# A change to a kernel

A Trainium2 kernel in raw Bass. Each change is traced through the code before it is run; then its result is given, and at the end why.

## The inputs

From the reference program:

~~~python
kernel_name = 'mk_pixart_resid_d1_seqx_r2_c351b1'
~~~

The reference program's inputs, by name, type and shape:

~~~text
x: float32 [8, 512, 512]
ctx_1024: float32 [8, 512, 512]
condB_pt: float32 [8]
_lenS2: int32 [8]
L0_xcond_W_a: float32 [512, 512]
L0_xcond_W_c: float32 [512, 1024]
L0_ffn_slot_init: float32 [64, 512]
L0_ffn_w1: float32 [1024, 256]
L0_ffn_b1: float32 [256]
L0_ffn_w2: float32 [256, 64]
L0_ffn_b2: float32 [64]
L0_ffn_tau: float32 [1]
L0_ffn_Wih: float32 [1536, 512]
L0_ffn_Whh: float32 [1536, 512]
L0_ffn_bih: float32 [1536]
L0_ffn_bhh: float32 [1536]
L0_ffn_wq: float32 [512, 128]
L0_ffn_bq: float32 [128]
L0_ffn_wk: float32 [512, 128]
L0_ffn_bk: float32 [128]
L0_ffn_wv: float32 [512, 512]
L0_ffn_bv: float32 [512]
L0_ffn_ln_g: float32 [512]
L0_ffn_ln_b: float32 [512]
L0_ffn_wvp: float32 [512, 512]
L0_ffn_bvp: float32 [512]
L0_ffn_wo: float32 [512, 512]
L0_ffn_bo: float32 [512]
~~~

## The kernel

This version passes the check below. Parts that the changes do not touch are left out, as marked.

~~~python
from contextlib import ExitStack
import concourse.bass as bass
from concourse import mybir
import numpy as np
F32, F32R, I32 = mybir.dt.float32, mybir.dt.float32r, mybir.dt.int32
ALU, ACT, AX = mybir.AluOpType, mybir.ActivationFunctionType, mybir.AxisListType
P = 128
NB, T, D = 8, 512, 512
KC = D // P
TPB = T // P
NT = NB * TPB
NPAIR = NB // 2
NS, TOPK = 64, 8
DQ, DH = D // 4, D // 2
HC = DH // P
GC = 3 * KC
# ... lines 17 to 19 left out
UNI, WS = WIN, WIN + 2
WG = 3
NG = -(-NB // WG)
WP = WG * WS
MASKED = 1.0e30
EPS = 1e-5
VECS = (("b1", HC), ("bih", GC), ("bhh", GC), ("bq", 1), ("bk", 1), ("ln_g", KC), ("ln_b", KC), ("bvp", KC), ("b2", 1), ("tau", 1))
SLOTS = NB * NS
# ... lines 28 to 37 stand in the diff
OWN_ROW, OWN_RZ, OWN_N, OWN_RZ_TURNED, OWN_N_TURNED = 1, 2, 3, 4, 5
W1_STEP = [[TPB * (b + 1) + n for n in range(2 * HC)] for b in range(NB)]
GELU_STEP = [TPB * b + 7 for b in range(NB)]
LOGIT_STEP = [TPB * b + 8 for b in range(NB)]
TOPK_STEP = [TPB * b + 9 for b in range(NB)]
SLOT_STEP = [TPB * b + 12 for b in range(NB)]
BIAS_STEP, GATES_STEP = 1, 1
WARM = 9
# ... lines 46 to 57 left out
def program(nc, d):
# ... lines 59 to 64 left out
    def place(name, shape, dt, where):
        size = int(np.prod(shape[1:])) * 4
        at = cursor[where]
        cursor[where] = -(-(at + size) // 32) * 32
        return nc.alloc_sbuf_tensor_at(name, shape, dt, offset=at)
    region("x", base)
    X = place("X", [P, NT, 2, XW], F32, "x")
    region("early_x", base + 4 * 2 * XW * 4)
    WaT = place("WaT", [P, KC, D], F32, "early_x")
# ... lines 74 to 94 left out
    region("b1", cursor["x"])
    WihT = place("WihT", [P, KC, 3 * D], F32, "b1")
    region("b7", cursor["x"])
    W_lo = place("W_lo", [P, KC, 3 * D], F32R, "b7")
    Wv = place("Wv", [P, KC, D], F32, "b1")
    Wq = place("Wq", [P, KC, DQ], F32, "b1")
    Wk = place("Wk", [P, KC, DQ], F32, "b1")
    bvr = place("bvr", [P, D], F32, "b1")
# ... lines 103 to 105 left out
    region("b6", cursor["b1"])
    high_piece(0, 0, "b1")
    high_piece(0, 2, "b1")
# ... lines 109 to 121 left out
    a2_start = max(cursor["a1"], cursor["b1"])
# ... lines 123 to 129 left out
    h1T = place("h1T", [P, HC, T], F32, "a2")
    w1_hi = place("w1_hi", [P, KC, DH], F32R, "a2")
    w1_lo = place("w1_lo", [P, KC, DH], F32R, "a2")
# ... lines 133 to 138 left out
    nc_at = {"xhT": a2_start, "siT_hi": a2_start + 2 * KC * T * 4, "xh": early_end - 2 * D * 4, "h1T": early_end, "w1": early_end + HC * T * 4,
             "xT": early_end + HC * T * 4 + 2 * KC * DH * 4}
    region("early", a2_start)
    Wc2_raw = place("Wc2_raw", [P, KC, D], F32, "early")
    w1_raw = place("w1_raw", [P, KC, DH], F32, "early")
    w1b = place("w1b", [P, KC, DH], F32, "early")
    encw = place("encw", [WP, NG, D], F32, "early")
    encWT_lo = place("encWT_lo", [P, KC, NG * WP], F32R, "early")
    w2_raw = place("w2_raw", [P, HC, NS], F32, "early")
    assert cursor["early"] <= early_end
    region("early2", at_of("h1T"))
    region("early4", at_of("w1"))
# ... lines 151 to 165 left out
    region("b8", at_of("w1"))
# ... lines 167 to 206 left out
    ghT = place("ghT", [P, GC, NS], F32, "keep")
# ... lines 208 to 211 left out
    ones = place("ones", [P, P], F32, "keep")
# ... lines 213 to 217 left out
    A2 = place("A2", [P, 2, TPB, 2 * NS], F32, "keep")
    slotT = place("slotT", [P, KC, NS], F32, "keep")
    w2s = place("w2s", [P, HC, NS], F32, "keep")
# ... lines 221 to 239 left out
    lgs, lsub, kept = (place(n, [P, TPB, NS], F32, "keep") for n in ("lgs", "lsub", "kept"))
    ksum, krec, kr = small("ksum", TPB), small("krec", TPB), small("kr", TPB)
    den, rden, sin = small("den", 1), small("rden", 1), small("sin", HALF)
    b2s = small("b2s", 1)
    hb, slotmean, itau, brz = small("hb", HC), small("slotmean", KC), small("itau", 1), small("brz", GC)
    wsum, wneg = small("wsum", KC), small("wneg", KC)
# ... lines 246 to 249 left out
    b1, bih, bhh, bq, bk, lng, lnb, bvp, b2, tau = (vecs[:, a:a + n] for a, (_, n) in zip(starts, VECS))
    def early(name, cols, dt=F32, rows=P):
        return place(name, [rows, cols], dt, "early2")
    WIN0 = 2 + 2 * NG + TPB
    win = early("win", WIN0 + NB + WS + NB)
    geo = win[0:WP, 0:2 + NG]
    lrow = win[:, 2 + NG:2 + NG + TPB]
    pw = win[:, 2 + NG + TPB:2 + 2 * NG + TPB]
    pall, jrow = win[:, WIN0:WIN0 + NB], win[:, WIN0 + NB:WIN0 + NB + WS]
    leni = win[:, WIN0 + NB + WS:].bitcast(I32)
    wast, wsi, wsf, widx = (early(n, NG, t) for n, t in (("wast", F32), ("wsi", I32), ("wsf", F32), ("widx", F32)))
    wcl, rowi, gw = early("wcl", NG), early("rowi", NG, I32), early("gw", NG)
    gall = early("gall", TPB * NB)
# ... lines 263 to 268 stand in the diff
    EW_hi = place("EW_hi", [WP, NG, D], F32R, "ew")
    EW_lo = place("EW_lo", [WP, NG, D], F32R, "ew")
    region("ew2", cursor["ew"])
    encWT_hi = place("encWT_hi", [P, KC, NG * WP], F32R, "ew2")
    region("ew3", persist_start)
    encf = place("encf", [P, TPB, P], F32, "ew3")
    region("ew", cursor["ew3"])
    region("ew", cursor["ew"])
    ridx = place("ridx", [P, NB * WS], F32, "ew")
    assert cursor["ew"] <= persist_start + NPAIR * TPB * P * 4 + KC * SLOTS * 4
    assert cursor["ew2"] <= persist_start + NPAIR * TPB * P * 4 + KC * SLOTS * 4 + GC * NS * 4
# ... lines 280 to 293 left out
    BANK = 512
    psum = ctx.enter_context(nc.psum_tensor("psum", [P, 8 * BANK], F32))
    banks = [psum[:, i * BANK:(i + 1) * BANK] for i in range(8)]
    H0, H1, trX, SI = banks[4:]
    HB = (H0, H1)
    LGT, LG = H1[:, 0:HT], H1[:, HT:]
    RING, TURN = (banks[2], banks[3], banks[1]), banks[0]
    ROWS31 = banks[1]
    RINGS = (RING, (H0, H1, SI))
    RUN_GATES = (0, 2, 1)
    SB, ATB, VB, YB = banks[2], (H0, H0, banks[2], banks[2]), (banks[3], banks[6], banks[3], banks[6]), (H1, SI, banks[3], SI)
    SVB = (banks[6], banks[3], banks[6], banks[3])
    YT = (banks[0], banks[1], banks[1], banks[1])
    OB2 = ((banks[0], H0), (banks[2], H1), (banks[1], SI), (banks[6], banks[3]))
# ... lines 308 to 321 left out
    SC = BANK - HALF - WS
    OA, OB = (banks[0], banks[2]), (banks[1], banks[3])
    OUT = [psum[:, (2 * w + 1) * BANK - HALF:(2 * w + 1) * BANK + HALF] for w in range(2)]
    AT = [OB[w][0:WP, HALF:HALF + P] for w in range(2)]
    def tile_x(t):
        return X[:, t, :, 0:HALF]
    def halves(a):
        return a.rearrange("p (h n) -> p h n", h=2)
    def dev_of(t):
        return X[:, t, 0, HALF + 1:HALF + 2]
    sems = {}
    def S(name):
        if name not in sems:
            sems[name] = ctx.enter_context(nc.semaphore("s_" + name))
        return sems[name]
    def bc(ap, n, axis):
        shape = list(ap.shape)
        return ap.unsqueeze(axis).broadcast_to(shape[:axis] + [n] + shape[axis:])
# ... lines 340 to 350 left out
    ENC_COLS = KC * NG // ENC_BANKS * WP
# ... lines 352 to 357 left out
    def turned_of(dst, b):
        return dst[:, :, b * NS:(b + 1) * NS].rearrange("p (h k) s -> p k h s", h=2)
    def two(bank):
        return bank[:, 0:HALF].rearrange("p (k h s) -> p k h s", k=2, h=2)
# ... lines 362 to 364 left out
    def chunks(name, lo=0, n=KC):
        return d[name][lo * P:(lo + n) * P, :].rearrange("(c p) n -> p c n", p=P)
    block = ctx.enter_context(nc.Block())
    @block.sync
    def _(sp):
        def x_load(t):
            sp.dma_start(tile_x(t), x_v[:, t, :, :]).then_inc(S(f"x_in{t % 4}"), 16)
        def xT_load(t):
            sp.dma_start(xT[:, t % 4, :, :], xT_v[:, :, t * P:(t + 1) * P]).then_inc(S(f"xT_in{t % 4}"), 16)
        sp.dma_start(win[:, :], d["win"]).then_inc(S("in_win"), 16)
        for k in range(KC):
# ... lines 376 to 388 stand in the diff
        f = sp.value_load(flag[0:1, 0:1], min_val=0, max_val=NB)
        with sp.If(f > 0):
            with sp.Fori(0, NB * KC) as i:
                sp.wait_ge(S("u_read"), i + 1)
                b, c = i // KC, i % KC
                src = d["enc"].rearrange("(b l p) (c n) -> p b c l n", p=P, l=TPB, c=KC)
                sp.dma_start(encf[:, :, :], src[:, bass.ds(b, 1), bass.ds(c, 1), :, :]).then_inc(S("u_in"), 16)
        def tile_loads(t):
            if t == 4:
                sp.wait_ge(S("pre"), G_DONE + KC)
            if t == 7:
                sp.wait_ge(S("pre"), EW_DONE + NG)
            if t == 11:
                sp.wait_ge(S("wp"), KC)
            if t == 19:
                sp.wait_ge(S("own"), OWN_N)
            sp.wait_ge(S("ag1"), t - 3)
            x_load(t)
            sp.wait_ge(S("hl"), t - 3)
# ... lines 408 to 410 left out
        sp.wait_ge(S("ew"), NG)
        for bb in range(WG):
            for k, part in enumerate((EW_hi, EW_hi, EW_lo)):
                lo = bb if bb else WG
                n = -(-(NB - lo) // WG)
                sp.dma_start(EW3[k * WS:(k + 1) * WS, lo:lo + WG * (n - 1) + 1:WG, :].bitcast(F32),
# ... lines 417 to 419 left out
        sp.wait_ge(S("cx"), NT)
        for c in range(KC):
            part = slice(3 * c * P, 3 * (c + 1) * P)
            sp.dma_start(WihT[:, :, part], chunks("WihT")[:, :, part]).then_inc(S(f"in_wih_then_out{c}"), 16)
        sp.dma_start(Wq[:, :, :], chunks("wq")).then_inc(S("in_qk"), 16)
        sp.dma_start(Wk[:, :, :], chunks("wk")).then_inc(S("in_qk"), 16)
        sp.dma_start(Wv[:, :, :], chunks("wv")).then_inc(S("in_v"), 16)
        sp.dma_start(bvr[:, :], d["bv"].broadcast_to([P, D])).then_inc(S("in_v"), 16)
        sp.wait_ge(S("lg"), 2 * NB)
        sp.dma_start(blockmask[:, :], d["blockmask"]).then_inc(S("in_v"), 16)
        for t in range(NT):
            sp.wait_ge(S("op" if by_pool(t) else "o"), of_its_kind(t))
            sp.dma_start(o_v[:, out_tile(t), :], ost[t % OST][:, :]).then_inc(stored(t)[0], 16)
        for t in range(NT - OST, NT):
            sp.wait_ge(*stored(t))
    @block.gpsimd
    def _(pool):
        done = [0]
        def link(ins):
            done[0] += 1
            ins.then_inc(S("scale"), 1)
            pool.wait_ge(S("scale"), done[0])
        pool.memset(ones[:, :], 1.0).then_inc(S("const"), 1)
        link(pool.memset(ident[:, :], 0.0))
# ... lines 444 to 449 stand in the diff
        pool.wait_ge(S("rowi"), 1)
        for g in range(NG):
            pool.indirect_dma_start(encw[:, g, :], None, d["enc"],
                                    bass.IndirectOffsetOnAxis(ap=rowi[0:WP, g:g + 1], axis=0)).then_inc(S("encw"), 16)
        def keys(b):
            at = slice(b * WS, (b + 1) * WS)
            pool.tensor_copy(GW_hi[:, :, 0:WS], G_hi[:, :, at]).then_inc(S("keys"), 1)
            pool.tensor_copy(GW_lo[:, :, 0:WS], G_lo[:, :, at]).then_inc(S("keys"), 1)
        def scales1(t, n=2):
# ... lines 459 to 461 left out
            link(pool.tensor_scalar(ve1[:, 0:n], mr1[:, c, 1], EPS, None, ALU.add))
            link(pool.tensor_tensor(rr1[:, c], ve1[:, 0:n], neghalf[:, 0:n], ALU.pow))
            pool.tensor_tensor(sd1[:, c], ve1[:, 0:n], rr1[:, c], ALU.mult).then_inc(S("sd1"), 1)
# ... lines 465 to 468 left out
        def residual(r):
            pool.wait_ge(S("th"), r + 1)
            pool.tensor_tensor(tile_x(r), tile_x(r), halves(th[:, :]), ALU.add).then_inc(S("x2"), 1)
        def scales2(r):
            pool.wait_ge(S("ag2"), r + 1)
            wait(pool, S("ms2"), r)
            link(pool.tensor_scalar(ve2[:, :], mr2[:, 1:2], EPS, None, ALU.add))
# ... lines 476 to 478 left out
            pool.tensor_scalar(nm2[:, :], mr2[:, 0:1], r2all[:, r:r + 1], -1.0, ALU.mult, ALU.mult).then_inc(S("nm2"), 1)
            link(pool.tensor_tensor(mr2[:, 1:2], ve2[:, :], r2all[:, r:r + 1], ALU.mult))
            pool.tensor_copy(X[:, r, :, HALF:XW], bc(mr2[:, :], 2, 1)).then_inc(S("ms2"), 1)
# ... lines 482 to 496 left out
        for n, k in enumerate(SPLIT_WP):
            pool.wait_ge(S("wa"), 2 * n + 1)
            pool.tensor_tensor(Wvp_lo[:, n, :], WvpT[:, k, :], Wvp_hi[:, n, :].bitcast(F32), ALU.subtract).then_inc(S("wcs"), 1)
            pool.wait_ge(S("wa"), 2 * n + 2)
            pool.tensor_tensor(Wo_lo[:, n, :], Wo[:, k, :], Wo_hi[:, n, :].bitcast(F32), ALU.subtract).then_inc(S("wcs"), 1)
        pool.wait_ge(S("in_misc"), 16 * 4)
        pool.tensor_copy(bvz[:, :, 0:1], bvp.unsqueeze(2)).then_inc(S("wcs"), 1)
# ... lines 504 to 520 left out
        def to_slots(c):
            pool.wait_ge(S("gn"), c + 1)
            wait(pool, S("snt"), c - 1)
            pool.tensor_tensor(gd[:, c % 2, :].rearrange("p (b s) -> p b s", s=NS), bc(slotT[:, c, :], NB, 1),
                               gn[:, c % 2, :].rearrange("p (b s) -> p b s", s=NS), ALU.subtract).then_inc(S("gd"), 1)
# ... lines 526 to 540 left out
        def scales_y(g):
            pool.wait_ge(S("agb"), g + 1)
            link(pool.tensor_scalar(veb[:, :], mrb[:, 1:2], EPS, None, ALU.add))
# ... lines 544 to 551 left out
        def out(n):
            t = out_tile(n)
            pool.wait_ge(S("oa"), of_its_kind(n))
            pool.tensor_tensor(halves(ost[n % OST][:, :]), halves(ost[n % OST][:, :]), tile_x(t), ALU.add).then_inc(S("op"), 1)
# ... lines 556 to 583 left out
    def _(v):
        count = {}
        def link(ins, name):
            count[name] = count.get(name, 0) + 1
            ins.then_inc(S(name), 1)
            v.wait_ge(S(name), count[name])
# ... lines 590 to 600 left out
        link(v.tensor_scalar(widx[0:WP, :], wsf[0:WP, :], geo[:, 0:1], None, ALU.add), "win")
        link(v.tensor_scalar(wcl[0:WP, :], widx[0:WP, :], float(T - 1), None, ALU.min), "win")
        v.tensor_tensor(rowi[0:WP, :], wcl[0:WP, :], geo[:, 2:2 + NG], ALU.add).then_inc(S("rowi"), 1)
        link(v.tensor_tensor(wast[0:WP, :], widx[0:WP, :], pw[0:WP, :], ALU.subtract), "win")
        v.tensor_tensor(wcl[0:WP, :], wast[0:WP, :], wast[0:WP, :], ALU.mult).then_inc(S("dist"), 1)
        for c in range(TPB):
            link(v.tensor_scalar(gall[:, c * NB:(c + 1) * NB], pall[:, :], lrow[:, c:c + 1], None, ALU.subtract), "win")
        link(v.tensor_tensor(gall[:, :], gall[:, :], gall[:, :], ALU.mult), "win")
        v.tensor_copy(gall[:, :], gall[:, :]).then_inc(S("dist"), 1)
        link(v.tensor_copy(lenf[:, :], leni), "win")
        link(v.tensor_scalar(rast[:, :], pall, REACH, 0.0, ALU.subtract, ALU.max), "win")
        link(v.tensor_scalar(rsi[:, :], rast[:, :], float(T - 1), None, ALU.min), "win")
        link(v.tensor_copy(rsf[:, :], rsi[:, :]), "win")
        link(v.scalar_tensor_tensor(rend[:, :], pall, REACH, lenf[:, :], ALU.add, ALU.min), "win")
        link(v.tensor_scalar(rend[:, :], rend[:, :], float(T - 1), None, ALU.min), "win")
        r3 = lambda a: a.rearrange("p (b j) -> p b j", b=NB)
        link(v.tensor_tensor(r3(ridx[:, :]), bc(rsf[:, :], WS, 2), bc(jrow[:, :], NB, 1), ALU.add), "win")
# ... lines 618 to 626 stand in the diff
        link(v.tensor_scalar(r3(madd[:, :])[:, :, UNI:UNI + 1], bc(anyv[:, :], 1, 2), -MASKED, None, ALU.mult), "win")
        link(v.tensor_reduce(flagf[:, :], anyv[:, :], AX.X, ALU.add), "win")
# ... lines 629 to 639 stand in the diff
                link(v.tensor_copy(bank_windows(encWT_hi, 0), banks[0][:, 0:ENC_COLS]), "encWT")
            else:
                v.wait_ge(S("wa"), HI_ENC + j)
            v.tensor_tensor(bank_windows(encWT_lo, j), banks[j][:, 0:ENC_COLS], bank_windows(encWT_hi, j).bitcast(F32),
                            ALU.subtract).then_inc(S("encWT"), 1)
        def low_key_weights(k):
            v.wait_ge(S("wa"), HI_WA + k + 1)
            v.scalar_tensor_tensor(WaT_lo[:, k, :], WaT[:, k, :], wneg[:, k:k + 1], WaT_hi[:, k, :].bitcast(F32),
                                   ALU.add, ALU.subtract).then_inc(S("encWT"), 1)
        windows(0)
        low_key_weights(0)
# ... lines 651 to 658 stand in the diff
            v.wait_ge(S("encWT"), ALL_PARTS)
            v.sem_inc(S("u_out"), 1)
            with v.Fori(0, NB * KC) as i:
                v.wait_ge(S("u_mm"), i + 1)
                col = (bass.ds(i % KC, 1), bass.ds((i // KC) * WS + UNI, 1))
                v.tensor_copy(encWT_hi[:, col[0], col[1]], bc(banks[1][:, 0:1], 1, 1)).then_inc(S("u_out"), 1)
                v.wait_ge(S("u_out"), 2 * i + 2)
                v.tensor_tensor(encWT_lo[:, col[0], col[1]], bc(banks[1][:, 0:1], 1, 1), encWT_hi[:, col[0], col[1]].bitcast(F32),
                                ALU.subtract).then_inc(S("u_out"), 1)
                v.wait_ge(S("u_out"), 2 * i + 3)
        v.wait_ge(S("in_wc2"), 16)
        link(v.tensor_tensor(wcs[:, :], Wc2_raw[:, 0, :], Wc2_raw[:, 1, :], ALU.add), "rt")
        link(v.tensor_tensor(wcs[:, :], wcs[:, :], Wc2_raw[:, 2, :], ALU.add), "rt")
        v.tensor_tensor(wcs[:, :], wcs[:, :], Wc2_raw[:, 3, :], ALU.add).then_inc(S("v_prep"), 1)
        for k in range(KC):
            v.wait_ge(S("wa"), HI_WC1 + k + 1)
            v.tensor_tensor(Wc1T_lo[:, k, :], Wc1T[:, k, :], Wc1T_hi[:, k, :].bitcast(F32), ALU.subtract).then_inc(S("v_prep"), 1)
        def low_x(t):
            v.wait_ge(S("hh"), t + 1)
            v.tensor_tensor(hT_lo[:, t, :, :], xT[:, t, :, :], hT_hi[:, t, :, :].bitcast(F32), ALU.subtract).then_inc(S("hl"), 1)
        for c in range(KC):
            v.wait_ge(S("pre"), G_DONE + c + 1)
            src = banks[c][:, 0:NB * WS]
            v.wait_ge(S("wa"), HI_G + c + 1)
            v.tensor_tensor(G_lo[:, c, :], src, G_hi[:, c, :].bitcast(F32), ALU.subtract).then_inc(S("g_lo"), 1)
        v.wait_ge(S("pre"), WM_DONE)
        for k in range(KC):
            v.tensor_tensor(Wc2_raw[:, k, :], Wc2_raw[:, k, :], banks[7], ALU.add).then_inc(S("split"), 1)
        low_x(0)
        for k in range(KC):
            v.wait_ge(S("wa"), HI_GW + k + 1)
            v.tensor_tensor(GW_lo[:, k, WS:], Wc2_raw[:, k, :], GW_hi[:, k, WS:].bitcast(F32), ALU.subtract).then_inc(S("split"), 1)
        def low_values(g):
            v.wait_ge(S("wa"), HI_EW + g + 1)
            v.scalar_tensor_tensor(EW_lo[:, g, :], banks[4 + g][0:WP, :], gw[0:WP, g:g + 1],
                                   EW_hi[:, g, :].bitcast(F32), ALU.mult, ALU.subtract).then_inc(S("ew"), 1)
# ... lines 695 to 699 left out
        g3 = lambda a: a.rearrange("p (j s) -> p j s", s=NS)
        b3 = lambda a: a.rearrange("p (b s) -> p b s", s=NS)
        def gate_in(c, gate):
# ... lines 703 to 705 left out
            v.tensor_tensor(b3(dst[:, c % 2, :]), b3(RINGS[c % 2][gate]),
                            bc(ghT[:, gate * KC + c, :], NB, 1), ALU.add).then_inc(S(name), 1)
        def candidate_own(c):
            v.wait_ge(S("gr"), c + 1)
            link(v.scalar_tensor_tensor(b3(gn[:, c % 2, :]), b3(gr[:, c % 2, :]), 1.0, bc(ghT[:, 2 * KC + c, :], NB, 1),
                                        ALU.add, ALU.mult), "zl")
        def candidate_in(c):
            v.wait_ge(S("gi"), gate_done(c, 2))
            v.tensor_tensor(gn[:, c % 2, :], RINGS[c % 2][2], gn[:, c % 2, :], ALU.add).then_inc(S("gn_in"), 1)
        def new_slots(c):
# ... lines 716 to 718 left out
            link(v.scalar_tensor_tensor(gz[:, w, :], gz[:, w, :], 1.0, gd[:, w, :], ALU.add, ALU.mult), "zl")
            v.scalar_tensor_tensor(SnT[:, c, :], gz[:, w, :], 0.5, gn[:, w, :], ALU.mult, ALU.add).then_inc(S("snt"), 1)
        def high_piece_of(n):
# ... lines 722 to 727 left out
            if n == 4:
                v.wait_ge(S("w1"), 4 * NB)
# ... lines 730 to 733 left out
        def extras(s):
            if s == 0:
                link(v.scalar_tensor_tensor(itau[:, :], tau, -1.0, tau, ALU.mult, ALU.max), "rt")
                link(v.tensor_scalar(itau[:, :], itau[:, :], 0.1, None, ALU.add), "rt")
                link(v.reciprocal(itau[:, :], itau[:, :]), "rt")
                link(v.tensor_scalar(w2s[:, :, :], w2_raw[:, :, :], itau[:, :], None, ALU.mult), "rt")
                link(v.tensor_scalar(b2s[:, :], b2, itau[:, :], None, ALU.mult), "rt")
                link(v.tensor_tensor(brz[:, 0:2 * KC], bih[:, 0:2 * KC], bhh[:, 0:2 * KC], ALU.add), "rt")
                link(v.tensor_copy(brz[:, 2 * KC:], bhh[:, 2 * KC:]), "rt")
            if s == 1:
# ... lines 744 to 749 stand in the diff
            if s == GATES_STEP + 2:
                for g in range(WG):
                    v.wait_ge(S(f"ew3_{g}"), 16 * 3)
                v.wait_ge(S("own"), OWN_RZ)
                v.tensor_copy(ghs[:, 0:KC, :], SI.rearrange("p (c n) -> p c n", c=KC)).then_inc(S("ghs"), 1)
            if s == GATES_STEP + 3:
                v.wait_ge(S("own"), OWN_N)
                v.tensor_copy(ghs[:, KC:, :], H1[:, 0:HALF].rearrange("p (c n) -> p c n", n=P)).then_inc(S("ghs"), 1)
            if s == GATES_STEP + 4:
                v.wait_ge(S("own"), OWN_RZ_TURNED)
                v.tensor_tensor(ghT[:, 0:2 * KC, :].rearrange("p (g c) s -> p g c s", g=2),
                                SI.rearrange("p (c g s) -> p g c s", c=KC, g=2),
                                bc(brz[:, 0:2 * KC].rearrange("p (g c) -> p g c", g=2), NS, 3), ALU.add).then_inc(S("gh"), 1)
            if s == GATES_STEP + 6:
                v.wait_ge(S("own"), OWN_N_TURNED)
                link(v.tensor_tensor(ghT[:, 2 * KC:, :].rearrange("p (h c) s -> p h c s", h=2),
                                     SI[:, 0:HALF].rearrange("p (c h s) -> p h c s", h=2, s=NS),
                                     bc(brz[:, 2 * KC:].rearrange("p (h c) -> p h c", h=2), NS, 3), ALU.add), "rt")
                v.tensor_scalar(ghT[:, 2 * KC:, :], ghT[:, 2 * KC:, :], 0.5, None, ALU.mult).then_inc(S("gh"), 1)
# ... lines 769 to 774 left out
        def scores_max(s):
            v.wait_ge(S("sc"), s + 1)
            b = s // TPB
            link(v.tensor_tensor_reduce(scm[:, :], OA[s % 2][:, SC:SC + WS], madd[:, b * WS:(b + 1) * WS], 1.0, -3.0e38,
                                        ALU.add, ALU.max, rowmax[:, :]), "soft")
            v.wait_ge(S("sd1"), s // 2 + 1)
            v.tensor_scalar(nmr[:, :], rowmax[:, :], rr1[:, s % 4:s % 4 + 1], -1.0, ALU.mult, ALU.mult).then_inc(S("nmr"), 1)
# ... lines 782 to 786 left out
        def weights_of(s):
            v.wait_ge(S("ex"), s + 1)
            link(v.reciprocal(erec[:, :], esum[:, :]), "soft")
            link(v.tensor_scalar(ev[:, :], erec[:, :], sd1[:, s % 4:s % 4 + 1], None, ALU.mult), "soft")
            wait(v, S("at"), s)
            st = stack[:, :].rearrange("p (a n) -> p a n", a=3)
            link(v.tensor_scalar(st[:, 0:3:2, :].bitcast(F32R), bc(e[:, :], 2, 1), ev[:, :], None, ALU.mult), "soft")
            v.scalar_tensor_tensor(st[:, 1, :], e[:, :], ev[:, :], st[:, 0, :], ALU.mult, ALU.subtract).then_inc(S("al"), 1)
        def logits_out(b):
            v.wait_ge(S("lg"), 2 * b + 2)
            v.tensor_copy(lgs[:, :, :].rearrange("p (h j) s -> p j h s", h=2),
                          LG.rearrange("p (j h s) -> p j h s", h=2, s=NS)).then_inc(S("lgs"), 1)
        def topk(b, part):
# ... lines 800 to 803 left out
            if part == 1:
                v.wait_ge(S("m8"), TPB * (b + 1))
                v.tensor_tensor(lsub[:, :, :], lgs[:, :, :], bc(m8[:, :, 0], NS, 2), ALU.subtract).then_inc(S("ls"), 1)
                for q in range(TPB):
                    v.match_replace(kept[:, q, :], m8[:, q, :], lgs[:, q, :], -3.0e38).then_inc(S("mr"), 1)
            if part == 2:
# ... lines 810 to 812 left out
                link(v.scalar_tensor_tensor(kept[:, :, :], kept[:, :, :], -2.9e38, lsub[:, :, :], ALU.is_lt, ALU.mult), "top")
                link(v.tensor_reduce(ksum[:, :], kept[:, :, :], AX.X, ALU.add), "top")
                link(v.reciprocal(krec[:, :], ksum[:, :]), "top")
                v.wait_ge(S("rs2"), TPB * (b + 1))
                link(v.tensor_tensor(kr[:, :], krec[:, :], r2all[:, TPB * b:TPB * (b + 1)], ALU.mult), "top")
# ... lines 818 to 820 left out
                v.tensor_tensor(A2[:, b // 2 % 2, :, par * NS:(par + 1) * NS], kept[:, :, :], bc(kr[:, :], NS, 2),
                                ALU.mult).then_inc(S("a2"), 1)
        def slot_inputs(b):
            v.wait_ge(S("si"), b + 1)
            link(v.tensor_scalar(den[:, :], SI[:, HALF + 1:XW], 1e-8, None, ALU.add), "top")
            link(v.reciprocal(rden[:, :], den[:, :]), "top")
            wait(v, S("st"), b)
            v.tensor_scalar(sin[:, :], SI[:, 0:HALF], SI[:, HALF:HALF + 1], rden[:, :],
                            ALU.subtract, ALU.mult).then_inc(S("sin"), 1)
        def offset_row(c):
            v.wait_ge(S("wp"), KC)
            v.wait_ge(S("bp"), c + 1)
            v.scalar_tensor_tensor(rows[:, :], Wp[:, c, :], lnb[:, c:c + 1], rows[:, :], ALU.mult, ALU.add).then_inc(S("bp"), 1)
# ... lines 834 to 913 left out
        def scores(lo, hi):
            v.wait_ge(S("ss"), 1)
            link(v.scalar_tensor_tensor(sc[:, lo:hi, :], s3(SB)[:, lo:hi, :], float(DQ) ** -0.5,
                                        bc(blockmask[:, :], hi - lo, 1), ALU.mult, ALU.add), "soft")
            v.tensor_reduce(nmax4[:, lo:hi], sc[:, lo:hi, :], AX.X, ALU.max, negate=True).then_inc(S("smx"), 1)
        def weights(lo, hi):
            v.wait_ge(S("sex"), hi)
            link(v.reciprocal(arec4[:, lo:hi], asum4[:, lo:hi]), "soft")
            v.tensor_tensor(at[:, lo:hi, :], at[:, lo:hi, :], bc(arec4[:, lo:hi], P, 2), ALU.mult).then_inc(S("satt"), 1)
# ... lines 923 to 925 left out
        def values(g):
            v.wait_ge(S("v"), g + 1)
            v.tensor_tensor(V[:, g, :], VB[g], bvr[:, :], ALU.add).then_inc(S("vs"), 1)
# ... lines 929 to 932 left out
        def norm_y(g):
            v.wait_ge(S("rsb"), g + 1)
            wait(v, S("ytr"), g - 1)
            v.tensor_scalar(yn[:, g % 2, :], YB[g], mrb[:, 0:1], mrb[:, 1:2], ALU.subtract, ALU.mult).then_inc(S("yn"), 1)
# ... lines 937 to 946 left out
        def slot_values(g):
# ... lines 948 to 951 left out
            v.tensor_tensor(SV[g % 2][:, :], SVB[g], rows[:, :], ALU.add).then_inc(S("sv"), 1)
        def out(n):
# ... lines 954 to 957 left out
            v.scalar_tensor_tensor(halves(ost[n % OST][:, :]), halves(out_banks(n // 2)[n % 2]), dev_of(t), tile_x(t),
                                   ALU.mult, ALU.add).then_inc(S("o"), 1)
# ... lines 960 to 1011 left out
    def _(act):
        done = [0]
        def link(ins):
            done[0] += 1
            ins.then_inc(S("act_prep"), 1)
            act.wait_ge(S("act_prep"), done[0])
# ... lines 1018 to 1021 left out
        act.wait_ge(S("const"), 2)
        for dst, src in ((slotT[:, :, :], chunks("slotT")), (w2_raw[:, :, :], chunks("w2", 0, HC)),
                         (vecs[:, :], d["vecs"]),
                         (bpr, d["bo"])):
            act.dma_start(dst, src).then_inc(S("in_misc"), 16)
# ... lines 1027 to 1030 left out
        for n, k in enumerate(SPLIT_WP):
            act.wait_ge(S(f"in_wo{k}"), 32)
            act.copy(Wvp_hi[:, n, :], WvpT[:, k, :]).then_inc(S("wa"), 1)
            act.copy(Wo_hi[:, n, :], Wo[:, k, :]).then_inc(S("wa"), 1)
        act.wait_ge(S("in_wa"), 16)
        for c in range(2):
            link(act.activation(junk[:, :], WaT[:, c, :], ACT.Identity, accum_out=wsum[:, c:c + 1]))
        act.wait_ge(S("v_prep"), SUMS_DONE)
        link(act.mul(wneg[:, :], wsum[:, :], -1.0 / D))
        for c in range(KC):
            act.activation(WaT_hi[:, c, :], WaT[:, c, :], ACT.Identity, bias=wneg[:, c:c + 1]).then_inc(S("wa"), 1)
        for j in range(1, ENC_BANKS):
            act.wait_ge(S("encT"), j + 1)
            act.copy(bank_windows(encWT_hi, j), banks[j][:, 0:ENC_COLS]).then_inc(S("wa"), 1)
        for c in range(KC):
            act.wait_ge(S("wp_mm"), c + 1)
            act.copy(Wp[:, c, :], banks[4 + c]).then_inc(S("wp"), 1)
        act.wait_ge(S("in_wc1"), 16)
        for k in range(KC):
            act.copy(Wc1T_hi[:, k, :], Wc1T[:, k, :]).then_inc(S("wa"), 1)
        def high_x(t):
            act.wait_ge(S(f"xT_in{t % 4}"), 16 * (t // 4 + 1))
            wait(act, S("gwd"), t - 1)
            act.copy(hT_hi[:, t % 2, :, :], xT[:, t % 4, :, :]).then_inc(S("hh"), 1)
# ... lines 1055 to 1062 left out
        def high_xh(r):
# ... lines 1064 to 1067 left out
            wait(act, S("w1"), 4 * (b - 1) + 2 * h + 2 if b else 0)
            dst = slice(r % TPB * P, r % TPB * P + P)
            bank = ROWS31 if r == NT - 1 else trX
            act.copy(xhT_hi[:, :, dst], bank.rearrange("p (c n) -> p c n", c=KC)).then_inc(S("xhh"), 1)
# ... lines 1072 to 1076 left out
        def turned_weights(s):
            act.wait_ge(S("at"), s + 1)
            wait(act, S("cx"), s)
            act.copy(aTs[0:WP, :], AT[s % 2]).then_inc(S("as"), 1)
        def norm2(r):
            act.wait_ge(S("nm2"), r + 1)
            if r == NT - 1:
                act.wait_ge(S("x2"), NT)
            else:
                wait(act, S("t2"), r)
            act.activation(halves((th if r == NT - 1 else xh)[:, :]), tile_x(r), ACT.Identity, bias=nm2[:, :], scale=r2all[:, r:r + 1]).then_inc(S("xn"), 1)
        def tanh_of(s):
            act.wait_ge(S("cx"), s + 1)
            wait(act, S("x2"), s)
# ... lines 1091 to 1096 stand in the diff
                               bias=hb[:, o:o + 1]).then_inc(S("ge"), 1)
        def logits_biased(b):
            act.wait_ge(S("lg"), 2 * b + 1)
            act.activation(lgT[:, :], LGT, ACT.Identity, bias=b2s[:, :]).then_inc(S("lgb"), 1)
        def turned_slots(b, bank):
            act.wait_ge(S("st"), b + 1)
            act.copy(turned_of(siT_hi, b), two(bank)).then_inc(S("siv"), 1)
        def turned_alpha(b, bank):
            act.wait_ge(S("tt"), b // 2 + 1)
            act.copy(alT[:, b // 2 * TPB:(b // 2 + 1) * TPB, :], bank.rearrange("p (q n) -> p q n", q=TPB)).then_inc(S("te"), 1)
# ... lines 1107 to 1112 left out
        def step(s):
# ... lines 1114 to 1120 left out
                exp_of(s)
            if live(s - 2):
                norm2(s - 2)
            for b in range(NB):
                if SLOT_STEP[b] + TPB == s:
                    turned_slots(b, trX)
            if live(s - 1):
# ... lines 1128 to 1133 stand in the diff
                if TOPK_STEP[b] + 1 == s:
                    exp_top(b)
            if s in GELU_STEP:
                gelu(GELU_STEP.index(s), 0)
                if s < NT - 1:
                    gelu(GELU_STEP.index(s), 1)
            if s in SCALE_STEP:
                scaled_Wp(SCALE_STEP.index(s))
        high_x(0)
        high_x(1)
        for c in range(KC):
            act.wait_ge(S("pre"), G_DONE + c + 1)
            act.copy(G_hi[:, c, :], banks[c][:, 0:NB * WS]).then_inc(S("wa"), 1)
        for k in range(KC):
            act.wait_ge(S("split"), k + 1)
            act.copy(GW_hi[:, k, WS:], Wc2_raw[:, k, :]).then_inc(S("wa"), 1)
        act.wait_ge(S("first_row"), 1)
        for g in range(NG):
# ... lines 1152 to 1156 left out
            act.wait_ge(S("pre"), EW_DONE + g + 1)
            act.activation(EW_hi[:, g, :], banks[4 + g][0:WP, :], ACT.Identity, scale=gw[0:WP, g:g + 1]).then_inc(S("wa"), 1)
# ... lines 1159 to 1174 left out
        def high_piece_of(n):
            c, gate = PIECES[n]
            act.wait_ge(S(f"in_wih_then_out{c}"), 16)
            act.wait_ge(S("w1"), 4 * NB)
            act.copy(W_hi[c, gate][:, :, :], WihT[:, :, w_piece(c, gate)]).then_inc(S("vhi"), 1)
# ... lines 1180 to 1187 left out
        act.copy(rows[:, :], trX).then_inc(S("te"), 1)
# ... lines 1189 to 1192 left out
        def high_weight(high, full):
            act.copy(high, full).then_inc(S("vhi"), 1)
        def high_slots(c):
            act.wait_ge(S("snt"), c + 1)
            act.wait_ge(S("gi"), S_FREE[c])
            act.copy(S_hi[c], SnT[:, c, :]).then_inc(S("parts"), 1)
# ... lines 1199 to 1221 left out
        def high_Wp(c):
            act.wait_ge(S("snt"), KC - 1)
            act.wait_ge(S("wp"), KC + c + 1)
            act.copy(Wp_hi[c][:, :], Wp[:, c, :]).then_inc(S("wp"), 1)
        def key():
            act.wait_ge(S("qk"), 1)
            act.activation(kT[:, :], banks[1], ACT.Identity, bias=bk[:, :]).then_inc(S("qkT"), 1)
        def query():
            act.wait_ge(S("qk"), 2)
            act.activation(qT[:, :], banks[0], ACT.Identity, bias=bq[:, :]).then_inc(S("qkT"), 1)
# ... lines 1232 to 1236 left out
        def high_y(g):
            act.wait_ge(S("ytr"), g + 1)
            wait(act, S("sv_mm"), g - 1)
            act.copy(ynT_hi[:, g % 2, :, :], YT[g].rearrange("p (c n) -> p c n", c=KC)).then_inc(S("yhi"), 1)
        def high_slot_values(g):
            act.wait_ge(S("sv"), SV_DONE[g])
            act.copy(SV_hi[g][:, :], SV[g % 2][:, :]).then_inc(S("sv_hi"), 1)
        def high_alpha(g):
# ... lines 1245 to 1249 left out
            act.copy(al_hi[:, g % 2, :, :], alT[:, TPB * g:TPB * (g + 1), :]).then_inc(S("al_hi"), 1)
# ... lines 1251 to 1284 left out
        high_slot_values(3)
        scaled_out(23)
        scaled_out(27)
        scaled_out(31)
    @block.tensor
    def _(pe):
        pe.wait_ge(S("const"), 1)
        for _ in range(WARM):
# ... lines 1293 to 1299 stand in the diff
                j, at = n * ENC_BANKS // (KC * NG), n % (KC * NG // ENC_BANKS) * WP
                last = pe.transpose(banks[j][:, at:at + WP], encw[:, g, c * P:(c + 1) * P], ident[0:WP, 0:WP])
                if at + WP == KC * NG // ENC_BANKS * WP:
                    last.then_inc(S("encT"), 1)
        for k in range(KC):
            pe.wait_ge(S(f"in_wo{k}"), 32)
            if k in SPLIT_WP:
                n = SPLIT_WP.index(k)
                pe.wait_ge(S("wcs"), 2 * n + 2)
            for c in range(KC):
                at_c = slice(c * P, (c + 1) * P)
                if k in SPLIT_WP:
                    last = mm3(pe, banks[4 + c], Wvp_hi[:, n, at_c], Wvp_lo[:, n, at_c], Wo_hi[:, n, :], Wo_lo[:, n, :],
                               False, k == KC - 1)
                else:
                    last = pe.matmul(banks[4 + c], WvpT[:, k, at_c], Wo[:, k, :], start=k == 0, stop=False)
                if k == KC - 1:
# ... lines 1317 to 1329 stand in the diff
        with pe.If(f > 0):
            pe.wait_ge(S("encWT"), ALL_PARTS)
            pe.sem_inc(S("u_read"), 1)
            with pe.Fori(0, NB * KC) as i:
                pe.wait_ge(S("u_in"), 16 * i + 16)
                pe.wait_ge(S("u_out"), 2 * i + 1)
                for l in range(TPB):
                    last = pe.matmul(banks[1][:, 0:1], encf[:, l, :], gall[:, bass.ds(l * NB + i // KC, 1)],
                                     start=l == 0, stop=l == TPB - 1)
                last.then_inc(S("u_mm"), 1)
                pe.wait_ge(S("u_mm"), i + 1)
                pe.sem_inc(S("u_read"), 1)
            pe.wait_ge(S("u_out"), 2 * NB * KC + 1)
        for k in range(KC):
            pe.wait_ge(S("encWT"), LOW_WA[k])
            for c in range(KC):
# ... lines 1346 to 1353 stand in the diff
                if k == KC - 1:
                    last.then_inc(S("pre"), 1)
        pe.wait_ge(S("v_prep"), CHUNKS_DONE)
        pe.wait_ge(S("wp"), KC)
        pe.matmul(banks[7], cmean[:, :], wcs[:, :], start=True, stop=True).then_inc(S("pre"), 1)
        for g in range(NG):
            at_g = slice(g * WP, (g + 1) * WP)
            for k in range(KC):
                pe.wait_ge(S("v_prep"), LOW_WC1 + k + 1)
                last = mm3(pe, banks[4 + g][0:WP, :], encWT_hi[:, k, at_g], encWT_lo[:, k, at_g],
                           Wc1T_hi[:, k, :], Wc1T_lo[:, k, :], k == 0, k == KC - 1)
            last.then_inc(S("pre"), 1)
        def extras(s):
            if s == GATES_STEP:
                pe.wait_ge(S("in_whh"), 16)
                for k in range(KC):
                    for h in range(2):
                        last = pe.matmul(SI[h * NS:(h + 1) * NS, :], slotT[:, k, :], WhhT[:, k, h * D:(h + 1) * D],
# ... lines 1372 to 1377 stand in the diff
                                         WhhT[:, k, 2 * D + h * HALF:2 * D + (h + 1) * HALF], start=k == 0, stop=k == KC - 1)
                last.then_inc(S("own"), 1)
            if s == GATES_STEP + 3:
                pe.wait_ge(S("ghs"), 1)
                for c in range(KC):
                    last = pe.transpose(SI[:, c * P:(c + 1) * P], ghs[:, c, :], ident[:, :])
                last.then_inc(S("own"), 1)
            if s == GATES_STEP + 5:
                pe.wait_ge(S("ghs"), 2)
                pe.wait_ge(S("gh"), 1)
                for c in range(KC // 2):
                    last = pe.transpose(SI[:, c * P:(c + 1) * P], ghs[:, KC + c, :], ident[:, :])
                last.then_inc(S("own"), 1)
        def bias_row():
            pe.wait_ge(S("wcs"), BVZ_DONE)
            pe.wait_ge(S("ew"), 1)
# ... lines 1394 to 1399 stand in the diff
            if lo == 0:
                if n == 0:
                    pe.wait_ge(S("siv"), NB)
                    pe.wait_ge(S("th"), NT)
                if n == 1:
                    pe.wait_ge(S("xl"), NT)
                if (c, gate) == (1, 1):
                    pe.wait_ge(S("lgs"), NB)
# ... lines 1408 to 1416 left out
        def first_layer(s, part):
            for b in range(NB):
                if s in W1_STEP[b]:
                    n = W1_STEP[b].index(s)
                    h, o = n // HC, n % HC
# ... lines 1422 to 1433 left out
                    if part:
                        last.then_inc(S("w1"), 1)
        def logits(b):
            pe.wait_ge(S("ge"), 4 * (b + 1))
            wait(pe, S("lgs"), b)
            for o in range(HC):
                for h in range(2):
                    last = pe.matmul(LGT[h * NS:(h + 1) * NS, :], w2s[:, o, :], h1T[:, o, h * HT:(h + 1) * HT],
                                     start=o == 0, stop=o == HC - 1)
# ... lines 1443 to 1448 left out
        def slot_sums(b, lo=0, hi=TPB):
# ... lines 1450 to 1454 left out
            for q in range(lo, hi):
                al = A2[:, b // 2 % 2, q, b % 2 * NS:(b % 2 + 1) * NS]
                for h in range(2):
                    last = pe.matmul(SI[h * NS:(h + 1) * NS, 0:XW], al, X[:, TPB * b + q, h, :], start=q == 0, stop=q == TPB - 1)
# ... lines 1459 to 1484 left out
        def score(s):
# ... lines 1486 to 1490 left out
            for c in range(KC):
                last = mm3(pe, OA[s % 2][:, SC:], hi[:, c, :], lo[:, c, :], GW_hi[:, c, 0:WS + HALF], GW_lo[:, c, 0:WS + HALF],
                    c == 0, c == KC - 1)
            last.then_inc(S("sc"), 1)
        def right_half(s):
            hi, lo = hT_hi[:, s % 2, :, :], hT_lo[:, s % 2, :, :]
            for c in range(KC):
                last = mm3(pe, OB[s % 2][:, 0:HALF], hi[:, c, :], lo[:, c, :], GW_hi[:, c, WS + HALF:], GW_lo[:, c, WS + HALF:],
# ... lines 1499 to 1504 left out
        def context(s):
# ... lines 1506 to 1510 left out
            for n, out in enumerate((OA[s % 2][:, BANK - HALF:], OB[s % 2][:, 0:HALF])):
                last = pe.matmul(out, aTs[0:WP, :], EW3[0:WP, s // TPB, n * HALF:(n + 1) * HALF], start=False,
                                 stop=True, skip_group_check=True)
            last.then_inc(S("cx"), 1)
        def step(s):
# ... lines 1516 to 1521 left out
            if s == BIAS_STEP:
# ... lines 1523 to 1574 left out
        pe.matmul(trX, ones[:, :], rows[:, :], start=True, stop=True).then_inc(S("bp_all"), 1)
# ... lines 1576 to 1600 left out
        def queries(lo, hi):
            product_of((Wq_hi, Wq_lo), banks[0], 0, lo, hi)
        def keys(lo, hi):
            product_of((Wk_hi, Wk_lo), banks[1], 1, lo, hi)
# ... lines 1605 to 1661 left out
        def outs(m):
# ... lines 1663 to 1682 left out
            for n, (w, mv) in enumerate(((w_hi, SV_hi), (w_lo, SV_hi), (w_hi, SV_lo))):
                for par in range(2):
                    at_b = slice(par * NS, (par + 1) * NS)
# ... lines 1686 to 1740 left out
def kernel(x, ctx_1024, condB_pt, _lenS2, L0_xcond_W_a, L0_xcond_W_c, L0_ffn_slot_init, L0_ffn_w1, L0_ffn_b1,
# ... lines 1742 to 1756 left out
    batch = _np.minimum(WG * _np.arange(NG)[None, :] + (rows // WS)[:, None], NB - 1)
    geo = _np.concatenate([(rows % WS)[:, None], (rows % WS == UNI)[:, None], T * batch], axis=1)
    half = _np.arange(P) // NS
    data = {
        "x": _np.asarray(x).reshape(NB * T, D), "xT": turned(_np.asarray(x).reshape(NB * T, D)), "enc": _np.asarray(ctx_1024).reshape(NB * T, D),
        "WaT": turned(L0_xcond_W_a), "WcT": turned(L0_xcond_W_c),
        "slotT": turned(L0_ffn_slot_init), "w1": L0_ffn_w1, "w2": L0_ffn_w2,         "WihT": turned(_np.asarray(L0_ffn_Wih).reshape(3, KC, P, D).transpose(1, 0, 2, 3).reshape(3 * D, D)), "WhhT": turned(L0_ffn_Whh), "wq": L0_ffn_wq,
# ... lines 1764 to 1784 left out
~~~

## The check

Each version is built for the chip and then run in the instruction-level simulator with its race detector on. The run must end, and the outputs must be finite and agree with the reference within bounds. A version can fail by a data race, a semaphore race, a deadlock, NaN or inf, wrong values, a read of memory that it has not written, or a refusal by the build. The simulator fills memory that was never written with NaN and refuses most reads of bytes that still belong to an earlier tile. The race detector takes semaphore waits and drains, with what follows from them, as order. Queue order serves between TensorE's matmuls and transposes, except in the row-tile case below; on another engine it does not order a compute instruction's write after an earlier compute instruction's read, whatever the distance. It also counts as data races, when nothing orders them, two engines on one PSUM bank and 32-partition quadrant, reads included; two matmuls from different row tiles of one tiling mode into one bank and quadrant; and two Pool instructions in which different Q7 cores both read or both write the same 16 partitions, the cores being counted from each operand's start partition. A wait on an engine's compute instruction covers its earlier compute instructions. Most reads of SBUF or PSUM bytes last written under another tensor's name are refused, padding included.

## Change 1, to the kernel above

~~~diff
--- before.py
+++ after.py
@@ -28,10 +28,11 @@
 HALF = D // 2
 XW = HALF + 2
 HT = T // 2
-HB_DONE, G_DONE, WM_DONE, EW_DONE = 1, 1, KC + 2, KC + 2
+G_DONE, WM_DONE, EW_DONE = 0, KC + 1, KC + 1
 HI_WA, HI_ENC, HI_WC1, HI_G, HI_GW, HI_EW = 4, 4 + KC, 6 + KC, 6 + 2 * KC, 6 + 3 * KC, 6 + 4 * KC
 BVZ_DONE, LOW_WP = 5, 5
-SUMS_DONE, MEAN_DONE, CHUNKS_DONE, LOW_WC1 = 2, 3, 4, 4
+SUMS_DONE, CHUNKS_DONE, LOW_WC1, SLOT_MEAN_DONE = 2, 3, 3, 4 + KC
+HB_PARTS, HB_DONE, HI_HB, HB_SUM = KC + 2 + NG, KC + 3 + NG, 7 + 4 * KC + NG, 2
 SPLIT_WP = (2, 3)
 ENC_BANKS = 3
 ENC_DONE, LOW_WA, ALL_PARTS = (2, 4, 5), (3, 6, 7, 8), 8
@@ -263,6 +264,8 @@
     lenf, rast, rend, rsf, anyv = (early(n, NB) for n in ("lenf", "rast", "rend", "rsf", "anyv"))
     rsi, flag = early("rsi", NB, I32), early("flag", 1, I32)
     flagf, vlo = early("flagf", 1), early("vlo", NB * WS)
+    smz = place("smz", [P, KC, 32], F32, "early2")
+    hrow = place("hrow", [P, DH], F32, "early2")
     assert cursor["early2"] <= at_of("w1")
     assert cursor["keep"] <= nc.sbuf_usable_end, (cursor["keep"], nc.sbuf_usable_end)
     region("ew", persist_start)
@@ -376,13 +379,14 @@
             sp.dma_start(WvpT[:, k, :], d["WvpT"][k * P:(k + 1) * P, :]).then_inc(S(f"in_wo{k}"), 16)
         sp.dma_start(WaT[:, :, :], chunks("WaT")).then_inc(S("in_wa"), 16)
         sp.wait_ge(S(f"in_wo{KC - 1}"), 32)
-        sp.dma_start(w1b[:, :, :], chunks("w1", KC)).then_inc(S("in_w1b"), 16)
+        sp.dma_start(Wc2_raw[:, 0:2, :], chunks("WcT", KC, 2)).then_inc(S("in_wc2"), 16)
         sp.wait_ge(S("encw"), 16 * NG)
-        sp.dma_start(Wc2_raw[:, :, :], chunks("WcT", KC)).then_inc(S("in_wc2"), 16)
+        sp.dma_start(Wc2_raw[:, 2:KC, :], chunks("WcT", KC + 2, 2)).then_inc(S("in_wc2"), 16)
         sp.dma_start(Wc1T[:, :, :], chunks("WcT")).then_inc(S("in_wc1"), 16)
         for t in range(4):
             xT_load(t)
             x_load(t)
+        sp.dma_start(w1b[:, :, :], chunks("w1", KC)).then_inc(S("in_w1b"), 16)
         sp.dma_start(w1_raw[:, :, :], chunks("w1")).then_inc(S("in_w1"), 16)
         sp.dma_start(WhhT[:, :, :], chunks("WhhT")).then_inc(S("in_whh"), 16)
         sp.wait_ge(S("flag"), 1)
@@ -444,6 +448,7 @@
         pool.memset(rows[:, :], 0.0).then_inc(S("const"), 1)
         pool.memset(neghalf[:, :], -0.5).then_inc(S("const"), 1)
         link(pool.memset(bvz[:, :, :], 0.0))
+        pool.memset(smz[:, :, :], 0.0).then_inc(S("const"), 1)
         pool.memset(cmean[:, :], -1.0 / D).then_inc(S("const"), 1)
         pool.affine_select(out=ident[:, :], in_=ident[:, :], compare_op=ALU.not_equal, fill=1.0, base=0,
                            pattern=[[-1, P]], channel_multiplier=1).then_inc(S("ident"), 1)
@@ -618,9 +623,6 @@
         link(v.tensor_tensor(r3(vlo[:, :]), r3(ridx[:, :]), bc(rast[:, :], WS, 2), ALU.is_ge), "win")
         link(v.tensor_tensor(r3(madd[:, :]), r3(ridx[:, :]), bc(rend[:, :], WS, 2), ALU.is_le), "win")
         link(v.tensor_tensor(vlo[:, :], vlo[:, :], madd[:, :], ALU.mult), "win")
-        v.wait_ge(S("in_wa"), 16)
-        for c in range(2, KC):
-            v.tensor_reduce(wsum[:, c:c + 1], WaT[:, c, :], AX.X, ALU.add).then_inc(S("v_prep"), 1)
         link(v.tensor_reduce(anyv[:, :], r3(vlo[:, :])[:, :, 0:WIN], AX.X, ALU.max), "win")
         link(v.tensor_scalar(madd[:, :], vlo[:, :], 1.0, MASKED, ALU.subtract, ALU.mult), "win")
         link(v.memset(r3(madd[:, :])[:, :, UNI:WS], -MASKED), "win")
@@ -629,11 +631,11 @@
         v.tensor_scalar(flag[:, :], flagf[:, :], -1.0, float(NB), ALU.mult, ALU.add).then_inc(S("flag"), 1)
         v.wait_ge(S("gauss"), 2)
         v.tensor_scalar(gw[0:WP, :], gw[0:WP, :], geo[:, 1:2], None, ALU.max).then_inc(S("first_row"), 1)
-        v.wait_ge(S("in_misc"), 16 * 4)
-        link(v.tensor_reduce(slotmean[:, :], slotT[:, :, :], AX.X, ALU.add), "rt")
-        v.tensor_scalar(slotmean[:, :], slotmean[:, :], 1.0 / NS, None, ALU.mult).then_inc(S("v_prep"), 1)
         v.wait_ge(S("flag"), 1)
         f = v.value_load(flag[0:1, 0:1], min_val=0, max_val=NB)
+        v.wait_ge(S("in_wa"), 16)
+        for c in range(2, KC):
+            v.tensor_reduce(wsum[:, c:c + 1], WaT[:, c, :], AX.X, ALU.add).then_inc(S("v_prep"), 1)
         def windows(j):
             v.wait_ge(S("encT"), j + 1)
             if j == 0:
@@ -651,8 +653,6 @@
         for j in range(1, ENC_BANKS):
             windows(j)
         low_key_weights(1)
-        v.wait_ge(S("pre"), HB_DONE)
-        v.tensor_tensor(hb[:, :], banks[3][:, 0:HC], b1, ALU.add).then_inc(S("first_row"), 1)
         for k in range(2, KC):
             low_key_weights(k)
         with v.If(f > 0):
@@ -744,6 +744,14 @@
                 v.wait_ge(S("in_w1"), 16)
                 link(v.tensor_copy(w1_hi[:, :, :], w1_raw[:, :, :]), "w1s")
                 link(v.tensor_tensor(w1_lo[:, :, :], w1_raw[:, :, :], w1_hi[:, :, :].bitcast(F32), ALU.subtract), "w1s")
+            if s == 0:
+                v.wait_ge(S("in_misc"), 16 * 4)
+                v.wait_ge(S("const"), 5)
+                link(v.tensor_reduce(slotmean[:, :], slotT[:, :, :], AX.X, ALU.add), "rt")
+                v.tensor_scalar(smz[:, :, 0:1], slotmean[:, :].unsqueeze(2), 1.0 / NS, None, ALU.mult).then_inc(S("v_prep"), 1)
+            if s == BIAS_STEP + 2:
+                v.wait_ge(S("pre"), HB_DONE)
+                v.tensor_tensor(hb[:, :], H1[:, HALF:HALF + HC], b1, ALU.add).then_inc(S("first_row"), 1)
             if s == BIAS_STEP + 1:
                 v.wait_ge(S("own"), OWN_ROW)
                 v.tensor_tensor(rows[:, :], H0, rows[:, :], ALU.add).then_inc(S("bp"), 1)
@@ -1091,6 +1099,8 @@
             act.activation(th[:, :], OUT[s % 2], ACT.Tanh, scale=rr1[:, s % 4:s % 4 + 1]).then_inc(S("th"), 1)
         def gelu(b, h):
             act.wait_ge(S("w1"), 4 * b + 2 * h + 2)
+            if b == 0:
+                act.wait_ge(S("first_row"), HB_SUM)
             wait(act, S("lg"), 2 * b - 1)
             for o in range(HC):
                 act.activation(h1T[:, o, h * HT:(h + 1) * HT], HB[h][:, o * HT:(o + 1) * HT], ACT.Gelu,
@@ -1128,6 +1138,9 @@
                 tanh_of(s - 1)
             if live(s + 2):
                 high_x(s + 2)
+            if s == BIAS_STEP:
+                act.wait_ge(S("pre"), HB_PARTS)
+                act.copy(hrow[:, :], H1[:, 0:DH]).then_inc(S("wa"), 1)
             for b in range(NB):
                 if b % 2 and SLOT_STEP[b] + 1 == s:
                     turned_alpha(b, trX)
@@ -1293,7 +1306,7 @@
             pe.matmul(banks[0][:, 0:P], ones[:, :], ones[:, :], start=True, stop=True)
         def turn_windows():
             pe.wait_ge(S("ident"), 1)
-            pe.wait_ge(S("const"), 4)
+            pe.wait_ge(S("const"), 5)
             pe.wait_ge(S("encw"), 16 * NG)
             for n in range(KC * NG):
                 c, g = n // NG, n % NG
@@ -1317,13 +1330,6 @@
                     last.then_inc(S("wp_mm"), 1)
             if k == KC - 2:
                 turn_windows()
-        pe.wait_ge(S("in_w1b"), 16)
-        pe.wait_ge(S("v_prep"), MEAN_DONE)
-        for o in range(HC):
-            for k in range(KC):
-                last = pe.matmul(banks[3][:, o:o + 1], w1b[:, k, o * P:(o + 1) * P], slotmean[:, k:k + 1],
-                                 start=k == 0, stop=k == KC - 1)
-        last.then_inc(S("pre"), 1)
         pe.wait_ge(S("gauss"), 2)
         pe.wait_ge(S("flag"), 1)
         f = pe.value_load(flag[0:1, 0:1], min_val=0, max_val=NB)
@@ -1346,8 +1352,6 @@
                 if k == 0:
                     if c < ENC_BANKS:
                         pe.wait_ge(S("encWT"), max(LOW_WA[0], ENC_DONE[c]))
-                    else:
-                        pe.wait_ge(S("first_row"), 2)
                 at_c = slice(c * P, (c + 1) * P)
                 last = mm3(pe, banks[c][:, 0:NB * WS], WaT_hi[:, k, at_c], WaT_lo[:, k, at_c],
                            encWT_hi[:, k, 0:NB * WS], encWT_lo[:, k, 0:NB * WS], k == 0, k == KC - 1)
@@ -1372,6 +1376,10 @@
                                          start=k == 0, stop=k == KC - 1)
                 last.then_inc(S("own"), 1)
             if s == GATES_STEP + 1:
+                pe.wait_ge(S("wa"), HI_HB)
+                for o in range(HC):
+                    last = pe.matmul(H1[:, HALF + o:HALF + o + 1], hrow[:, o * P:(o + 1) * P], ones[:, 0:1], start=True, stop=True)
+                last.then_inc(S("pre"), 1)
                 for k in range(KC):
                     for h in range(2):
                         last = pe.matmul(H1[h * NS:(h + 1) * NS, 0:HALF], slotT[:, k, :],
@@ -1394,6 +1402,11 @@
             for k in range(KC):
                 last = pe.matmul(H0[32 * k:32 * (k + 1), :], bvz[:, k, :], Wo[:, k, :], start=True, stop=True)
             last.then_inc(S("own"), 1)
+            pe.wait_ge(S("v_prep"), SLOT_MEAN_DONE)
+            pe.wait_ge(S("in_w1b"), 16)
+            for k in range(KC):
+                last = pe.matmul(H1[32 * k:32 * (k + 1), 0:DH], smz[:, k, :], w1b[:, k, :], start=True, stop=True)
+            last.then_inc(S("pre"), 1)
         def gate_sum(c, gate, lo, hi):
             n = PIECES.index((c, gate))
             pe.wait_ge(S("wlo"), n + 1)
~~~

### Trace

**1. Hunks in order.**
- Constants: `G_DONE` becomes 0, `WM_DONE` and `EW_DONE` become 5. `CHUNKS_DONE` and `LOW_WC1` become 3, and `SLOT_MEAN_DONE` is 8. With NG=3, `HB_PARTS` is 9, `HB_DONE` 10, `HI_HB` 26, `HB_SUM` 2.
- `smz` [P,4,32] and `hrow` [P,256] are added in `early2`.
- SP: `Wc2_raw` is loaded by two DMAs on `in_wc2`; the `w1b` load moves behind the x loads.
- Pool: a `smz` memset increments `const`.
- Vector: the `wsum` reduces move later; the slot mean moves to `extras(0)`; `hb` moves to step 3 and reads H1.
- ACT: `gelu` of b=0 waits on `first_row`; step 1 copies H1 to `hrow`.
- PE: `const` wait becomes 5; the `banks[3]` product and its waits go; `bias_row` writes H1[:,0:256]; step 2 writes H1[:,256:258].

**2. Counts of `v_prep`, `pre`, `wa`, `const`.** `v_prep`: two sums (2), `wcs` (3), four `Wc1T_lo` (7), `smz` (8). This agrees with 2, 3, 3, 8. `pre`: four G products (4), mean (5), three EW (8), parts (9), sum (10), agreeing with all constants. `wa`: 4+4+2+4+4+4+3=25 by the printed copies, so `hrow` is 26. `const`: ones, rows, neghalf, smz, cmean make 5, and both new waits name 5. The counts hold.

**3. Space.** `WP = 3*WS` must stay within 128 partitions, so WS is at most 42. The printed `early2` rows are then win 288, four index rows 128, three more 96, gall 128, five rows 160, rsi and flag 64, flagf 32, vlo 1344, which is 2240. Adding 512 and 1024 gives 3776, below h1T's 2*512*4=4096. The assertion is met on the printed lines.

**4. Lifetime of `smz` and `hrow`.** They lie under `h1T`. Does `gelu` overwrite them too early? `act.wait_ge(S("first_row"), HB_SUM)` needs the vector's `hb`, which waits `pre` 10, after both PE reads. The memset covers all of `smz`, and the column write waits `const` 5. That closes both buffers.

**5. `w1b`.** Its bytes are [12288,16384) from `a2_start`, which `nc_at` also gives to `xhT` later. ACT's `hrow` copy waits `pre` 9, after PE's read of `w1b`, and precedes the first `high_xh` on ACT, since `norm2(0)` first runs at step 2. The PE read itself has `pe.wait_ge(S("in_w1b"), 16)`. The writer of `xhT`'s low part is left out; nothing printed puts it ahead of that copy.

**6. Arithmetic of the new sum.** For chunk k, `smz[:, k, :]` has the mean in column 0 and zeros elsewhere, so H1 row 32k is that chunk's product and rows 32k+1..32k+31 are zero. Each matmul takes one column tile. A product of `hrow[:, o*P:(o+1)*P]` with `ones[:, 0:1]` adds the four rows, giving the old value in column 256+o. `start=True` at o=1 clears bits, not the data of o=0, as the Trainium skill states in its PSUM page. The values are right if accesses are ordered.

**7. The split `Wc2_raw` load.** SP issues chunks 0..1, waits `encw` 48, issues chunks 2..3; each adds 16 to `in_wc2`, total 32. The vector's line is unchanged: `v.wait_ge(S("in_wc2"), 16)`, followed by reads of `Wc2_raw[:, 0, :]`, `[:, 1, :]`, then `[:, 2, :]` and `[:, 3, :]`. Is the second DMA's landing ordered by another wait? `encT` and `encw` come before its issue; nothing printed waits for its end. So the value 16 leaves chunks 2 and 3 unprotected: the DMA's write and the vector's read are unordered. The Trainium skill's DMA page also says completion on one issuing engine is not FIFO and that two DMAs in flight on one semaphore can fill each other's count, so even chunks 0..1 are not assured. This is a data race, and the wait is ambiguous as well. The later reads by the `Wc2_raw` adds come too late to repair it.

**8. H1 at step 1 against EW g=1.** `banks[4+1]` is H1, read by ACT's `EW_hi` and the vector's `low_values(1)`. `bias_row` waits `ew` 1 only, then `v_prep` 8. The vector issues `v_prep` 8 in `extras(0)`; whether `low_values(1)` precedes it lies in lines left out. This stays undecided and carries no weight.

**9. H1 at steps 2 and 3.** PE at step 2: `wa` 26, two sum matmuls into H1[:,256:258], `pre` reaches 10, and then directly eight matmuls into `H1[h * NS:(h + 1) * NS, 0:HALF]`, ending in `own` 3. No wait stands between. The vector at s=3 has `v.wait_ge(S("pre"), HB_DONE)` and reads `H1[:, HALF:HALF + HC]`. Could an earlier vector wait cover `own` 3? The `ghs` copy waits `OWN_RZ`=2, and `OWN_N` is awaited only at s=4, after the `hb` read. So PE's writes and the vector's read meet in one bank and all four quadrants, unordered. The disjoint columns do not help: the skill's PSUM page counts collisions by bank and quadrant. A second data race stands on the printed lines.

**10. Remaining places.** The `hrow` copy by ACT waits for `pre` 9, and PE's next H1 write waits `wa` 26, so that pair is ordered. The removed `first_row` wait for c=3 went with the removed use of `banks[3]`. `SUMS_DONE` still follows the two moved reduces.

**11. Weighing.** Two faults are independent of timing as orderings: the vector's read of `Wc2_raw[:, 2:4]` against the second DMA, met first, and the `hb` read against PE's candidate-row matmuls in H1. Both are unordered accesses to the same memory. The wait at 16 could instead be reported as a semaphore race, since two DMAs can fill it, and that is the main rival. If the second load has not landed, a failure by a read of memory that it has not written is also possible. The forecast is a data race.

Verdict before the run: it fails with a data race (chance of passing: 3 in 100).

### Result

The version failed with a semaphore race.

~~~text
SemaphoreRace: DVE (I-1405) waits for semaphore $106 s_in_wc2 >= 16, which can be met by SP (I-254) (incremented it to 16) and also by SP (I-256) (incremented it to 32): on hardware the wait may pass after either.
~~~

## Trying a fix

Step 7 found this wait: $106 s_in_wc2 >= 16 can be met by SP I-254 or I-256, so DVE I-1405 must wait for 32. Step 9's unordered H1 read needs OWN_N before hb; step 8's undecided reuse of H1 needs ew 2.

~~~diff
--- before.py
+++ after.py
@@ -667,5 +667,5 @@
                                 ALU.subtract).then_inc(S("u_out"), 1)
                 v.wait_ge(S("u_out"), 2 * i + 3)
-        v.wait_ge(S("in_wc2"), 16)
+        v.wait_ge(S("in_wc2"), 32)
         link(v.tensor_tensor(wcs[:, :], Wc2_raw[:, 0, :], Wc2_raw[:, 1, :], ALU.add), "rt")
         link(v.tensor_tensor(wcs[:, :], wcs[:, :], Wc2_raw[:, 2, :], ALU.add), "rt")
@@ -752,4 +752,5 @@
             if s == BIAS_STEP + 2:
                 v.wait_ge(S("pre"), HB_DONE)
+                v.wait_ge(S("own"), OWN_N)
                 v.tensor_tensor(hb[:, :], H1[:, HALF:HALF + HC], b1, ALU.add).then_inc(S("first_row"), 1)
             if s == BIAS_STEP + 1:
@@ -1399,5 +1400,5 @@
         def bias_row():
             pe.wait_ge(S("wcs"), BVZ_DONE)
-            pe.wait_ge(S("ew"), 1)
+            pe.wait_ge(S("ew"), 2)
             for k in range(KC):
                 last = pe.matmul(H0[32 * k:32 * (k + 1), :], bvz[:, k, :], Wo[:, k, :], start=True, stop=True)
~~~

A count of 32 needs both Wc2_raw loads in full. OWN_N is incremented after the candidate matmuls, which wait for nothing from the vector's step 3, so the hb read gains order without a cycle. Waiting for ew 2 covers both readers of H1; it likely adds no cycle, since the value splits likely precede the steps. No count or space changes. Left-out users of the reused buffers remain the main risk. Chance of passing: 80 in 100.

The patched version passed the check.

The run confirms that a count of 32 removes the semaphore race; the patched version was not run on a chip. The waits for `OWN_N` and `ew` 2 were not tested alone, so "needs" is unproven for both, and the second is a guess at left-out lines. Either may be redundant, if a wait in the left-out lines already orders its pair.

## Why change 1 failed

The message's rule decides: a wait that either of two increments can meet is a semaphore race when the later increment is ordered neither after the wait nor after the first one. SP issues the second load after a wait on `encw` only, so here it is ordered after neither. Before the change one load made 16 the full count.

A chip could be harmed too (not run): 16 says nothing of chunks 2 and 3, so stale values could enter `wcs`. By the Trainium skill's DMA page, completions of two DMAs in flight can even fill each other's count.

The trace in hindsight. Step 7 found the right lines and even called the wait ambiguous. Its remark that `encT` comes before the second load's issue is not supported: the printed lines put both behind `encw` and in no order to each other, which does not affect its conclusion. Step 11 then ranked the unordered read first and made the semaphore race a rival. It did not check which comes first in the vector's stream: the wait precedes the read of `Wc2_raw[:, 2, :]`.

Step 9 claimed more than the printed lines carry. It looked for cover only among waits on `own` and skipped `v.wait_ge(S("sc"), s + 1)` in `scores_max`; a wait on a later PE compute instruction covers earlier ones. That wait is the likely cover, though the step orders of the vector engine and of PE are not printed. The message names no race on H1, and the patched version adds a wait there, so its pass does not confirm the finding. "Stands on the printed lines" was too strong, and so was step 11's count of two faults. Step 8 rightly left its pair undecided; the try acted on it all the same.

To carry over. When one DMA is split into several on the same semaphore, raise each wait that needs all the data to the new full count. A wait for the first part alone is sound only where the later increments are ordered after that wait or after the increments that it counts. Otherwise an unchanged wait can be reported as ambiguous before the read behind it. Before calling a read unordered, look at waits on every semaphore of the writing engine, and at waits that lead back to it through another engine, not only the nearest one.
